# A change to a kernel

A Trainium2 kernel in raw Bass. Each change is traced through the code before it is run; then its result is given, and at the end why.

## The inputs

From the reference program:

~~~python
kernel_name = 'mk_conv_preact_d1_conv_nchw512_05ad7e'
_drawn_inputs = setup_inputs
def setup_inputs(seed: int = 0):
    np.random.seed(seed)
    _w = jnp.asarray
    def _rec_inputs():
        import jax
        import jax.numpy as jnp
        _gk = jax.random.key(seed)
        x = -8.268e-05 + 0.9999 * jax.random.normal(jax.random.fold_in(_gk, 1), (32, 512, 56, 56), jnp.float32)
        return x
    x = _rec_inputs()
    def _L0_conv_setup():
        import jax, jax.numpy as jnp
        import numpy as np
        IN_C = 512
        OUT_C = 512
        S = 1
        EPS = 1e-05
        key = jax.random.key(seed)
        k1, k2 = jax.random.split(key)
        x = jax.random.normal(k1, (32, IN_C, 56, 56), dtype=jnp.float32)
        conv = jax.random.normal(k2, (IN_C + (OUT_C - 1) * S, 1, 1), dtype=jnp.float32)
        gamma = jnp.ones((OUT_C,), dtype=jnp.float32)
        beta = jnp.zeros((OUT_C,), dtype=jnp.float32)
        return {'x': x, 'conv': conv, 'gamma': gamma, 'beta': beta}
    _L0_conv_all = _L0_conv_setup()
    _L0_conv_in = {k: v for k, v in _L0_conv_all.items() if k in ('conv', 'gamma', 'beta', )}
    del _L0_conv_all
    return {
        "x": x,
        "L0_conv_conv": _L0_conv_in["conv"],
        "L0_conv_gamma": _L0_conv_in["gamma"],
        "L0_conv_beta": _L0_conv_in["beta"],
    }
def setup_inputs(seed=0):
    import zlib
    import numpy as np
    out = dict(_drawn_inputs(seed))
    spreads = {'L0_conv_gamma': (1.0, 0.2), 'L0_conv_beta': (0.0, 0.1)}
    factors = {}
    for name, (base, spread) in spreads.items():
        noise = np.random.default_rng([zlib.crc32(name.encode()), seed]).standard_normal(out[name].shape)
        drawn = base * np.exp(spread * noise) if base else spread * noise
        out[name] = jnp.asarray(drawn.astype(out[name].dtype))
    for name, factor in factors.items():
        out[name] = (out[name] * factor).astype(out[name].dtype)
    return out
~~~

## The kernel

This version passes the check below. Parts that the changes do not touch are left out, as marked.

~~~python
from contextlib import ExitStack
import numpy as np
import concourse.bass as bass
from concourse import mybir
F32 = mybir.dt.float32
F16 = mybir.dt.float16
ALU = mybir.AluOpType
ACT = mybir.ActivationFunctionType
AX_X = mybir.AxisListType.X
P = 128
GROUPS = 32
GN_EPS = 1e-5
BN_EPS = 1e-5
G_SCALE = 64.0
W_MAX = 1024.0
SPILLED = (3, 6, 9, 12)
THREE = (1, 2, 3, 5, 6, 7, 9, 10, 11, 12)
LO_DVE = 2
THREE2 = (1, 4, 8, 11)
STORE_LAG = 4
def conv_block_kernel(nc, x, conv, gamma, beta, group_avg, out):
    B, C, S = x.shape
    CT = C // P
    NCH = 7
    N = S // NCH
    PAIRS = B // 2
    U = 2 * NCH
    WCOLS = (2 * CT - 1) * P
    DCOLS = (CT - 1) * P
    NBANK = 7
    TAPS = conv.shape[0]
    NSP = len(SPILLED)
    FORMED = [l for l in range(U) if l not in SPILLED]
    NF = len(FORMED)
    assert NF % 2 == 0 and FORMED[:2] == [0, 1]
    NT, NT2 = len(THREE), len(THREE2)
    CH = CT // 2
    YS = 2
    YT = NSP // YS
    SPLITS = 3
    assert NSP % YS == 0 and NT % 2 == 0 and set(SPILLED) <= set(THREE)
    def blocks_of(chunks, three):
        blocks = []
        for l in chunks:
            if l in three:
                blocks += [(l, "both", 0), (l, "both", 1), (l, "low", 0), (l, "high", 0), (l, "low", 1),
                           (l, "high", 1)]
            else:
                blocks += [(l, "whole", ot) for ot in range(CT)]
        first = [[b[0] for b in blocks].index(l) for l in chunks] + [len(blocks)]
        return blocks, first
    BLOCKS, FIRST = blocks_of(range(U), THREE)
    NB = len(BLOCKS)
    short = -NB % NBANK
    rounds = (NB + short) // NBANK
    BANK = [b for i in range(rounds)
            for b in range(NBANK - ((i + 1) * short // rounds - i * short // rounds))]
    assert len(BANK) == NB
    BLOCKS2, FIRST2 = blocks_of(FORMED, THREE2)
    NB2 = len(BLOCKS2)
    assert NB2 % (NBANK + 1) == 0 and set(THREE2) <= set(FORMED)
    SUMS = [(0, "low", 0), (2, "high", 0), (1, "low", 1), (3, "high", 1)]
    RESULTS = []
# ... lines 64 to 69 left out
    PLACE = {l: q + (U if offset else 0) for q, (l, offset) in enumerate(RESULTS)}
    RELEASE = [PLACE[FORMED[r - 2]] + 1 - 2 - (U if r < 2 else 0) for r in range(NF)]
# ... lines 72 to 74 left out
    y_scratch = nc.dram_tensor("y_scratch", (PAIRS, NSP, P, CT * N), F32, kind="Internal").ap()
# ... lines 76 to 78 left out
    with ExitStack() as ctx:
        def sb(name, shape, dt=F32):
            return ctx.enter_context(nc.sbuf_tensor(name, shape, dt))
        def sem(name):
            return ctx.enter_context(nc.semaphore(name))
        xbuf = sb("xbuf", [P, 2, CT, S])
        split = sb("split", [P, SPLITS, 2, CT + CH, N], F16)
        y_sb = sb("y_sb", [P, YS, CT, N])
        work = sb("work", [P, 5 * CT * N])
        hankel = work[:, 0:WCOLS]
        diffs = work[:, WCOLS:WCOLS + 2 * DCOLS].rearrange("p (a u) -> p a u", a=2)
        taps = work[:, WCOLS + 2 * DCOLS:WCOLS + 2 * DCOLS + TAPS]
        chunks = work[:, :].rearrange("p (i t n) -> p i t n", i=5, t=CT)
        y_tmp = chunks[:, 0]
        both_sb = chunks[:, 1].rearrange("p (a t) n -> p a t n", a=2)
        x_sum = chunks[:, 2].rearrange("p (a t) n -> p a t n", a=2)
        g2 = chunks[:, 0:2]
        r2 = chunks[:, 2:4]
        x_sum2 = chunks[:, 4].rearrange("p (a t) n -> p a t n", a=2)
        w_hi = sb("w_hi", [P, WCOLS], F16)
# ... lines 99 to 117 left out
        y_stats = sb("y_stats", [P, CT, NCH, 6])
# ... lines 119 to 130 left out
        banks = [ctx.enter_context(nc.psum_tensor(f"y_ps{i}", [P, 512], F32)) for i in range(NBANK)]
        stat_ps = ctx.enter_context(nc.psum_tensor("stat_ps", [P, 512], F32))
# ... lines 133 to 144 left out
        g_ready = sem("g_ready")
        hi_ready = sem("hi_ready")
        lo_ready = sem("lo_ready")
        lo1_ready = sem("lo1_ready")
        x_sum_ready = sem("x_sum_ready")
        sum_hi_ready = sem("sum_hi_ready")
        sum_lo_ready = sem("sum_lo_ready")
        y_done = sem("y_done")
        both_moved = sem("both_moved")
        y_summed = sem("y_summed")
        y_counted = sem("y_counted")
        y_out = [sem(f"y_out_{i}") for i in range(YS)]
        dve_link = sem("dve_link")
# ... lines 158 to 172 left out
        sum_ready = sem("sum_ready")
        out_done = [sem(f"out_done_{i}") for i in range(U)]
        block = ctx.enter_context(nc.Block())
        def cols(k):
            return slice(k * N, (k + 1) * N)
        @block.sync
        def _(sp):
            def at(view, i, base):
                return view[base] if type(i) is int else view[base:][i]
            def chunk(view, i, base, l):
                return at(view, i, base)[l // NCH][:, :, cols(l % NCH)]
            def load_x(i, base, l):
                h, k = l // NCH, l % NCH
                sp.dma_start(xbuf[:, h, :, cols(k)], chunk(x_v, i, base, l)).then_inc(x_in[h][k], 16)
            def store_y(i, base, l):
                spill = SPILLED.index(l)
                slot = spill % YS
                sp.wait_ge(y_summed, CT * (NT * (i + base) + THREE.index(l) + 1))
                sp.dma_start(at(y_v, i, base)[spill], y_sb[:, slot]).then_inc(y_out[slot], 16)
            for l in range(2):
                load_x(0, 0, l)
            sp.dma_start(taps, conv_rows).then_inc(conv_in, 16)
            sp.dma_start(hankel, hankel_src).then_inc(conv_in, 16)
            sp.dma_start(gavg[:, :], group_avg).then_inc(const_in, 16)
            with nc.allow_non_contiguous_dma(reason="two vectors of 512 values"):
                sp.dma_start(gam[:, :], gamma.rearrange("(t p) -> p t", p=P)).then_inc(const_in, 16)
                sp.dma_start(bet[:, :], beta.rearrange("(t p) -> p t", p=P)).then_inc(const_in, 16)
            for l in range(2, U):
                load_x(0, 0, l)
            def pair(i, base, first=False, last=False):
                for l in range(U):
                    lagged = (l - 2) % U
                    if lagged in SPILLED and not (first and l < 2):
                        store_y(i, base + (l - 2) // U, lagged)
                    sp.wait_ge(lo_ready, U * (i + base) + l + 1)
                    sp.wait_ge(lo1_ready, U * (i + base) + l + 1)
                    load_x(i, 0 if last else base + 1, l)
# ... lines 210 to 213 left out
            for l in range(U - 2, U):
                if l in SPILLED:
                    store_y(0, PAIRS - 1, l)
            def load_y(i, base, spill):
                sp.dma_start(y_sb[:, spill % YS], at(y_v, i, base)[spill]).then_inc(y_back[spill % YS], 16)
            for slot in range(YS):
                sp.wait_ge(y_out[slot], 16 * YT * PAIRS)
                sp.wait_ge(y_counted, CT * (U * (PAIRS - 1) + SPILLED[NSP - YS + slot] + 1))
                load_y(0, 0, slot)
            def store_out(i, base, q):
                l, offset = RESULTS[q]
                sp.wait_ge(sum_ready, U * (i + base) - 2 + q + 1)
                sp.dma_start(chunk(out_v, i, base + offset, l),
                             xbuf[:, l // NCH, :, cols(l % NCH)]).then_inc(out_done[l], 16)
            def reload_x(i, base, l):
                sp.wait_ge(out_done[l], 16 * (i + base))
                load_x(i, base, l)
            def pair2(i, base, first=False, last=False):
                for q in range(U):
                    if first and q < 2:
                        continue
                    store_out(i, base, q)
                    if RESULTS[q][0] in SPILLED:
                        spill = SPILLED.index(RESULTS[q][0]) + YS
                        if spill < NSP:
                            load_y(i, base, spill)
                        elif not last:
                            load_y(i, base + 1, spill - NSP)
                    if q >= STORE_LAG and not (first and q < STORE_LAG + 2):
                        l, offset = RESULTS[q - STORE_LAG]
                        if not (last and offset == 0):
                            reload_x(i, base + offset + 1, l)
                    if q < STORE_LAG and not first:
                        l, offset = RESULTS[q - STORE_LAG + U]
                        reload_x(i, base + offset, l)
# ... lines 249 to 257 left out
        def _(dve):
            v = nc.vector
            links = [0, 0]
            def link(ins):
                links[1] += 1
                ins.then_inc(dve_link, 1)
                dve.wait_ge(dve_link, links[0] + links[1])
# ... lines 265 to 270 left out
            def pass_wait(source):
                v.tensor_copy(fence[:, :], source)
# ... lines 273 to 277 left out
            def second_moments(image):
                dve.wait_ge(gm_ready, image + 1)
                link(v.tensor_copy(g_mean[:, :], stat_ps[:, 0:CT]))
                link(v.tensor_tensor(dev[:, :], x_mv[:, :, 0], g_mean[:, :], ALU.subtract))
                link(v.tensor_tensor(dev2[:, :], dev[:, :], dev[:, :], ALU.mult))
                v.tensor_tensor(g_e[:, :], x_mv[:, :, 1], dev2[:, :], ALU.add).then_inc(ge_ready, 1)
            def variance(image):
                dve.wait_ge(gv_ready, image + 1)
                v.tensor_scalar(g_var[:, :], stat_ps[:, CT:2 * CT], GN_EPS, None, ALU.add).then_inc(var_ready, 1)
# ... lines 287 to 291 left out
            def coefficients(image, h):
                dve.wait_ge(std_ready, image + 1)
                newton(g_r[:, :], g_t[:, :], g_var[:, :], g_std[:, :])
                link(v.scalar_tensor_tensor(coef[:, h, 0, :], g_r[:, :], G_SCALE, g_t[:, :], ALU.mult, ALU.mult))
                link(v.scalar_tensor_tensor(coef[:, h, 1, :], g_mean[:, :], -1.0, coef[:, h, 0, :],
                                            ALU.mult, ALU.mult))
                v.tensor_copy(coef_all[:, image], coef[:, h]).then_inc(coef_ready, 1)
            def make_lo(h, k, place, n):
                dve.wait_ge(hi_ready, n + 1)
                v.tensor_tensor(split[:, place, 1, 0:LO_DVE], xbuf[:, h, 0:LO_DVE, cols(k)],
                                split[:, place, 0, 0:LO_DVE],
                                ALU.subtract).then_inc(lo_ready, 1)
            def sum_y(j, l, first):
                t = THREE.index(l)
                y = y_sb[:, SPILLED.index(l) % YS] if l in SPILLED else y_tmp
                if l in SPILLED and not (first and SPILLED.index(l) < YS):
                    spill = SPILLED.index(l)
                    dve.wait_ge(y_out[spill % YS], 16 * (YT * j + spill // YS))
                if l not in SPILLED and not (first and l == 0):
                    dve.wait_ge(y_counted, CT * (U * j + l))
                for ot, kind, row in SUMS:
                    dve.wait_ge(both_moved, CH * (NT * j + t) + row + 1)
                    block = BLOCKS.index((l, kind, row))
                    dve.wait_ge(y_done, NB * j + block + 1)
                    v.tensor_tensor(y[:, ot, :], banks[BANK[block]][:, 0:N], both_sb[:, t % 2, row, :],
                                    ALU.add).then_inc(y_summed, 1)
            def count_y(j, l):
                if l in THREE:
                    y = y_sb[:, SPILLED.index(l) % YS] if l in SPILLED else y_tmp
                    for place, (ot, _, _) in enumerate(SUMS):
                        dve.wait_ge(y_summed, CT * (NT * j + THREE.index(l)) + place + 1)
                        v.bn_stats(y_stats[:, ot, l % NCH, :], y[:, ot, :]).then_inc(y_counted, 1)
                else:
                    for ot in range(CT):
                        block = FIRST[l] + ot
                        dve.wait_ge(y_done, NB * j + block + 1)
                        v.bn_stats(y_stats[:, ot, l % NCH, :],
                                   banks[BANK[block]][:, 0:N]).then_inc(y_counted, 1)
            def image_moments(image, n):
                dve.wait_ge(y_counted, CT * (n + 1))
                pass_wait(y_stats[:, 0, NCH - 1, 0:1])
                for ot in range(CT):
                    last = v.bn_aggr(y_mv1[:, ot, :], y_stats[:, ot, :, :].rearrange("p k s -> p (k s)"))
                link(last)
                return v.tensor_copy(y_mv[:, :, image, :], y_mv1[:, :, :])
            def set_up_kernel():
                dve.wait_ge(conv_in, 32)
                link(v.tensor_reduce(w_scale[:, 0:1], taps, AX_X, ALU.max, apply_absolute_value=True))
                link(v.tensor_scalar(w_scale[:, 0:1], w_scale[:, 0:1], 1e-15, 1.0 / W_MAX, ALU.max, ALU.mult))
# ... lines 341 to 361 left out
            coefficients(0, 0)
            links[0], links[1] = links[0] + links[1], 0
            prologue_links = links[0] - 1
            AHEAD = 11
            LAST = (NCH - 1 - AHEAD) % NCH
            PER_IMAGE = 1 + 3 + 4 + 2 + 1
            def pair(j, first=False, last=False):
                for l in range(U):
                    h, k = l // NCH, l % NCH
                    n = U * j + l
                    image = 2 * j + h
                    if k == 0:
                        links[0], links[1] = prologue_links + PER_IMAGE * image, int(first and h == 0)
                    counted = range(l + AHEAD, l + AHEAD + 1)
                    if first and l <= LAST:
                        left = U - NCH
                        counted = range(NCH + left * l // (LAST + 1), NCH + left * (l + 1) // (LAST + 1))
                    if first and l <= LAST:
                        make_lo(h, k, l % SPLITS, n)
                    for c in counted:
                        if not (last and c >= U):
                            stats = count_x(j + c // U, c % U)
                            if c % NCH == NCH - 1:
                                link(stats)
                                channel_moments(c % U // NCH)
                    ahead = not (last and h == 1)
                    behind = (l - 2) % U
                    if ahead and k == LAST + 3:
                        variance(image + 1)
                    if behind in THREE and not (first and l < 2):
                        sum_y(j + (l - 2) // U, behind, first and l >= 2)
                    if not (first and l <= LAST):
                        make_lo(h, k, l % SPLITS, n)
                    if not (first and l < 2):
                        count_y(j + (l - 2) // U, behind)
                    if ahead and k == LAST + 1:
                        second_moments(image + 1)
                    if ahead and k == LAST + 3:
                        coefficients(image + 1, 1 - h)
                        assert links[1] == PER_IMAGE
                    if k == 1 and not (first and h == 0):
                        image_moments(image - 1, n - 2)
            pair(0, first=True)
            with dve.Fori(1, PAIRS - 1) as j:
                pair(j)
            pair(PAIRS - 1, last=True)
            for l in range(U - 2, U):
                if l in THREE:
                    sum_y(PAIRS - 1, l, False)
                count_y(PAIRS - 1, l)
            links[0], links[1] = prologue_links + PER_IMAGE * (B - 1) + 1, 0
            link(image_moments(B - 1, U * PAIRS - 1))
            for ot in range(CT):
# ... lines 415 to 419 left out
            link(v.scalar_tensor_tensor(b_var[:, :], v_sum[:, :], 1.0 / B, m_mv[:, :, 1], ALU.mult, ALU.add))
            v.tensor_scalar(b_var[:, :], b_var[:, :], w_scale[:, 2:3], None, ALU.add).then_inc(bvar_ready, 1)
            def batch_coefficients():
                dve.wait_ge(bstd_ready, 1)
# ... lines 424 to 462 left out
            def pair2(j, first=False):
                for l in range(U):
                    done, offset = RESULTS[l]
                    if l in SPILLED:
                        add_spilled(j, l)
                        continue
                    r = FORMED.index(l)
                    if not (first and r < 2):
                        add_formed(j + offset, done)
                    make_lo2(NF * j + r, r % 2)
                    if first and r == 0:
                        batch_coefficients()
# ... lines 475 to 479 left out
        @block.gpsimd
        def _(pool):
            p = nc.gpsimd
            def pair(j, first=False):
                for l in range(U):
                    h, k, n = l // NCH, l % NCH, U * j + l
                    if l in THREE:
                        t = THREE.index(l)
                        pool.wait_ge(g_ready, n + 1)
                        if not (first and t < 2):
                            pool.wait_ge(sum_hi_ready, NT * j + t - 1)
                        p.tensor_tensor(x_sum[:, t % 2], xbuf[:, h, 0:CH, cols(k)], xbuf[:, h, CH:, cols(k)],
                                        ALU.add).then_inc(x_sum_ready, 1)
                        pool.wait_ge(sum_hi_ready, NT * j + t + 1)
                        p.tensor_tensor(split[:, l % SPLITS, 1, CT:], x_sum[:, t % 2],
                                        split[:, l % SPLITS, 0, CT:], ALU.subtract).then_inc(sum_lo_ready, 1)
                    pool.wait_ge(hi_ready, n + 1)
                    p.tensor_tensor(split[:, l % SPLITS, 1, LO_DVE:CT], xbuf[:, h, LO_DVE:, cols(k)],
                                    split[:, l % SPLITS, 0, LO_DVE:CT], ALU.subtract).then_inc(lo1_ready, 1)
            pool.wait_ge(w_ready, 1)
            pair(0, first=True)
            with pool.Fori(1, PAIRS) as j:
                pair(j)
            def pair2(j, first=False):
                for l in THREE2:
                    r, t = FORMED.index(l), THREE2.index(l)
                    pool.wait_ge(g2_ready, NF * j + r + 1)
                    if not (first and t < 2):
                        pool.wait_ge(sum_hi2_ready, NT2 * j + t - 1)
                    p.tensor_tensor(x_sum2[:, t % 2], g2[:, r % 2, 0:CH], g2[:, r % 2, CH:],
                                    ALU.add).then_inc(x_sum2_ready, 1)
                    pool.wait_ge(sum_hi2_ready, NT2 * j + t + 1)
                    p.tensor_tensor(split[:, r % 2, 1, CT:], x_sum2[:, t % 2], split[:, r % 2, 0, CT:],
                                    ALU.subtract).then_inc(sum_lo2_ready, 1)
            pair2(0, first=True)
            with pool.Fori(1, PAIRS) as j:
                pair2(j)
        @block.scalar
        def _(act):
            a = nc.scalar
            def std(image):
                act.wait_ge(var_ready, image + 1)
                a.activation(g_std[:, :], g_var[:, :], ACT.Sqrt).then_inc(std_ready, 1)
            def normalise(j, l):
                h, k = l // NCH, l % NCH
                if k == 0:
                    act.wait_ge(coef_ready, 2 * j + h + 1)
                for ct in range(CT):
                    last = a.activation(xbuf[:, h, ct, cols(k)], xbuf[:, h, ct, cols(k)], ACT.Identity,
                                        bias=coef[:, h, 1, ct:ct + 1], scale=coef[:, h, 0, ct:ct + 1])
                last.then_inc(g_ready, 1)
            def make_hi(j, l, first):
                h, k, n = l // NCH, l % NCH, U * j + l
                if l in THREE:
                    act.wait_ge(x_sum_ready, NT * j + THREE.index(l) + 1)
                if l >= SPLITS:
                    act.wait_ge(y_done, NB * j + FIRST[l - SPLITS + 1])
                elif not first:
                    before = max(c for c in range(U) if c % SPLITS == l)
                    act.wait_ge(y_done, NB * (j - 1) + FIRST[before + 1])
                if l in THREE:
                    a.copy(split[:, l % SPLITS, 0, CT:], x_sum[:, THREE.index(l) % 2]).then_inc(sum_hi_ready, 1)
                act.wait_ge(g_ready, n + 1)
                a.copy(split[:, l % SPLITS, 0, 0:CT], xbuf[:, h, :, cols(k)]).then_inc(hi_ready, 1)
            def move_both(j, l, reused):
                t = THREE.index(l)
                if reused:
                    act.wait_ge(y_summed, CT * (NT * j + t - 1))
                for row in range(CH):
                    block = BLOCKS.index((l, "both", row))
                    act.wait_ge(y_done, NB * j + block + 1)
                    a.copy(both_sb[:, t % 2, row, :], banks[BANK[block]][:, 0:N]).then_inc(both_moved, 1)
            std(0)
            normalise(0, 0)
            def pair(j, first=False, last=False):
                for l in range(U):
                    if (l - 2) % U in THREE and not (first and l < 2):
                        move_both(j + (l - 2) // U, (l - 2) % U, not (first and THREE.index((l - 2) % U) < 2))
                    make_hi(j, l, first)
                    ahead = not (last and l >= NCH)
                    if l % NCH == 5 and ahead:
                        std(2 * j + l // NCH + 1)
                    if not (last and l == U - 1):
                        normalise(j + (l + 1) // U, (l + 1) % U)
            pair(0, first=True)
            with act.Fori(1, PAIRS - 1) as j:
                pair(j)
            pair(PAIRS - 1, last=True)
            for l in range(U - 2, U):
                if l in THREE:
                    move_both(PAIRS - 1, l, True)
            def fetch_coefficients(image, h):
                a.copy(coef[:, h], coef_all[:, image]).then_inc(coef2_ready, 1)
            def normalise2(j, l):
                h, k, r = l // NCH, l % NCH, FORMED.index(l)
                act.wait_ge(x_in[h][k], 16 * (PAIRS + j + 1))
                for ct in range(CT):
                    last = a.activation(g2[:, r % 2, ct, :], xbuf[:, h, ct, cols(k)], ACT.Identity,
                                        bias=coef[:, h, 1, ct:ct + 1], scale=coef[:, h, 0, ct:ct + 1])
                last.then_inc(g2_ready, 1)
# ... lines 580 to 596 left out
                    tiles, func = [(ot, BLOCKS2.index((l, "both", row))) for ot, _, row in SUMS], ACT.Identity
                else:
                    tiles, func = [(ot, BLOCKS2.index((l, "whole", ot))) for ot in range(CT)], ACT.Relu
# ... lines 600 to 603 left out
            def pair2(j, first=False):
                for l in FORMED:
                    h, r = l // NCH, FORMED.index(l)
                    if r == 0 or FORMED[r - 1] // NCH != h:
                        fetch_coefficients(2 * j + h, h)
                        act.wait_ge(coef2_ready, 2 * j + h + 1)
                    n = NF * j + r
                    if not (first and r < 2):
                        act.wait_ge(lo2_ready, n - 1)
                    normalise2(j, l)
                    if first and r == 2:
                        act.wait_ge(bn_ready, 1)
                    if not (first and r < 2):
                        done, offset = RESULTS[l]
                        relu(j + offset, done, first and r < 4)
                    make_hi2(j, l, first)
                    if first and r == 0:
                        act.wait_ge(bvar_ready, 1)
                        a.activation(b_std[:, :], b_var[:, :], ACT.Sqrt).then_inc(bstd_ready, 1)
            act.wait_ge(y_done, NB * PAIRS)
            act.wait_ge(y_counted, CT * U * PAIRS)
            pair2(0, first=True)
            with act.Fori(1, PAIRS) as j:
                pair2(j)
# ... lines 628 to 630 left out
        def _(pe):
            t = nc.tensor
            def group_means(image):
                pe.wait_ge(mv_ready, image + 1)
                t.matmul(stat_ps[:, 0:CT], gavg[:, :], x_mv[:, :, 0], start=True, stop=True).then_inc(gm_ready, 1)
            def group_variances(image):
                pe.wait_ge(ge_ready, image + 1)
                t.matmul(stat_ps[:, CT:2 * CT], gavg[:, :], g_e[:, :], start=True, stop=True).then_inc(gv_ready, 1)
            def form(ps, place, ot):
                for ct in range(CT):
                    tile = slice((ct + ot) * P, (ct + ot + 1) * P)
                    hi, lo = split[:, place, 0, ct, :], split[:, place, 1, ct, :]
                    t.matmul(ps, w_hi[:, tile], hi, start=(ct == 0), stop=False)
                    t.matmul(ps, w_hi[:, tile], lo, start=False, stop=False)
                    last = t.matmul(ps, w_lo[:, tile], hi, start=False, stop=(ct == CT - 1))
                return last
            def form_half(ps, place, kind, row):
                if kind == "both":
                    base, w = CT, [(w[:, CH * P:]) for w in (w_hi, w_lo)]
                else:
                    side = int(kind == "high")
                    base, w = side * CH, [w[:, side] for w in (d_hi, d_lo)]
                for c in range(CH):
                    tile = slice((c + row) * P, (c + row + 1) * P)
                    hi, lo = split[:, place, 0, base + c, :], split[:, place, 1, base + c, :]
                    t.matmul(ps, w[0][:, tile], hi, start=(c == 0), stop=False)
                    t.matmul(ps, w[0][:, tile], lo, start=False, stop=False)
                    last = t.matmul(ps, w[1][:, tile], hi, start=False, stop=(c == CH - 1))
                return last
            def products(j, l, first, next_image):
                pe.wait_ge(lo_ready, U * j + l + 1)
                pe.wait_ge(lo1_ready, U * j + l + 1)
                if l in THREE:
                    pe.wait_ge(sum_lo_ready, NT * j + THREE.index(l) + 1)
                for block in range(FIRST[l], FIRST[l + 1]):
                    if block == FIRST[l] + 2 and next_image is not None:
                        group_variances(next_image)
                    earlier = [b for b in range(block) if BANK[b] == BANK[block]]
                    before = [b for b in range(NB) if BANK[b] == BANK[block]]
                    if earlier:
                        bank_free(j, earlier[-1])
                    elif not first:
                        bank_free(j - 1, before[-1])
                    _, kind, row = BLOCKS[block]
                    ps = banks[BANK[block]][:, 0:N]
                    place = l % SPLITS
                    mm = form(ps, place, row) if kind == "whole" else form_half(ps, place, kind, row)
                    mm.then_inc(y_done, 1)
            def bank_free(j, block):
                l, kind, row = BLOCKS[block]
                if kind == "whole":
                    pe.wait_ge(y_counted, CT * (U * j + l) + row + 1)
                elif kind == "both":
                    pe.wait_ge(both_moved, CH * (NT * j + THREE.index(l)) + row + 1)
                else:
                    place = [(kind, row) == (k, r) for _, k, r in SUMS].index(True)
                    pe.wait_ge(y_summed, CT * (NT * j + THREE.index(l)) + place + 1)
            def products2(j, r, first):
                pe.wait_ge(lo2_ready, NF * j + r + 1)
                if FORMED[r] in THREE2:
                    pe.wait_ge(sum_lo2_ready, NT2 * j + THREE2.index(FORMED[r]) + 1)
                for block in range(FIRST2[r], FIRST2[r + 1]):
                    if block >= len(banks2):
                        bank2_free(j, block - len(banks2))
                    elif not first:
                        bank2_free(j - 1, block - len(banks2) + NB2)
                    _, kind, row = BLOCKS2[block]
                    ps = banks2[block % len(banks2)][:, 0:N]
                    mm = form(ps, r % 2, row) if kind == "whole" else form_half(ps, r % 2, kind, row)
                    mm.then_inc(y2_done, 1)
            def bank2_free(j, block):
                l, kind, row = BLOCKS2[block]
                tiles = CT * (NF * j + FORMED.index(l))
                if kind == "whole":
                    pe.wait_ge(relu_ready, tiles + row + 1)
                elif kind == "both":
                    pe.wait_ge(relu_ready, tiles + 1 + max(p for p, s in enumerate(SUMS) if s[2] == row))
                else:
                    place = [(kind, row) == (k, r) for _, k, r in SUMS].index(True)
                    pe.wait_ge(bn_summed, CT * (NT2 * j + THREE2.index(l)) + place + 1)
            pe.wait_ge(const_in, 48)
            group_means(0)
            group_variances(0)
            pe.wait_ge(w_ready, 1)
            def pair(j, first=False, last=False):
                for l in range(U):
                    h, k = l // NCH, l % NCH
                    if k == 2 and not (last and h == 1):
                        group_means(2 * j + h + 1)
                    products(j, l, first, 2 * j + h + 1 if k == 3 and not (last and h == 1) else None)
            pair(0, first=True)
            with pe.Fori(1, PAIRS - 1) as j:
                pair(j)
            pair(PAIRS - 1, last=True)
            pe.wait_ge(y_counted, CT * U * PAIRS)
            def pair2(j, first=False):
                for r in range(NF):
                    products2(j, r, first)
# ... lines 729 to 731 left out
def kernel(x, L0_conv_conv, L0_conv_gamma, L0_conv_beta):
    import concourse.bacc as bacc
    from concourse.bass_utils import run_bass_kernel_spmd
    B, C, H, W = x.shape
# ... lines 736 to 745 left out
    aps = [nc.dram_tensor(n, a.shape, F32, kind="ExternalInput").ap() for n, a in arrays.items()]
    out = nc.dram_tensor("out", (B, C, H * W), F32, kind="ExternalOutput").ap()
# ... lines 748 to 751 left out
~~~

## The check

Each version is built for the chip and then run in the instruction-level simulator with its race detector on. The run must end, and the outputs must be finite and agree with the reference within bounds. A version can fail by a data race, a semaphore race, a deadlock, NaN or inf, wrong values, a read of memory that it has not written, or a refusal by the build. The simulator fills memory that was never written with NaN and refuses most reads of bytes that still belong to an earlier tile.

## Change 1, to the kernel above

~~~diff
--- before.py
+++ after.py
@@ -14,9 +14,9 @@
 G_SCALE = 64.0
 W_MAX = 1024.0
 SPILLED = (3, 6, 9, 12)
-THREE = (1, 2, 3, 5, 6, 7, 9, 10, 11, 12)
 LO_DVE = 2
 THREE2 = (1, 4, 8, 11)
+AHEAD = 12
 STORE_LAG = 4
 def conv_block_kernel(nc, x, conv, gamma, beta, group_avg, out):
     B, C, S = x.shape
@@ -33,12 +33,13 @@
     FORMED = [l for l in range(U) if l not in SPILLED]
     NF = len(FORMED)
     assert NF % 2 == 0 and FORMED[:2] == [0, 1]
-    NT, NT2 = len(THREE), len(THREE2)
+    NT2 = len(THREE2)
     CH = CT // 2
     YS = 2
     YT = NSP // YS
     SPLITS = 3
-    assert NSP % YS == 0 and NT % 2 == 0 and set(SPILLED) <= set(THREE)
+    LAST = (NCH - 1 - AHEAD) % NCH
+    assert NSP % YS == 0 and 2 * CH * U % NBANK == 0
     def blocks_of(chunks, three):
         blocks = []
         for l in chunks:
@@ -49,13 +50,6 @@
                 blocks += [(l, "whole", ot) for ot in range(CT)]
         first = [[b[0] for b in blocks].index(l) for l in chunks] + [len(blocks)]
         return blocks, first
-    BLOCKS, FIRST = blocks_of(range(U), THREE)
-    NB = len(BLOCKS)
-    short = -NB % NBANK
-    rounds = (NB + short) // NBANK
-    BANK = [b for i in range(rounds)
-            for b in range(NBANK - ((i + 1) * short // rounds - i * short // rounds))]
-    assert len(BANK) == NB
     BLOCKS2, FIRST2 = blocks_of(FORMED, THREE2)
     NB2 = len(BLOCKS2)
     assert NB2 % (NBANK + 1) == 0 and set(THREE2) <= set(FORMED)
@@ -89,9 +83,7 @@
         diffs = work[:, WCOLS:WCOLS + 2 * DCOLS].rearrange("p (a u) -> p a u", a=2)
         taps = work[:, WCOLS + 2 * DCOLS:WCOLS + 2 * DCOLS + TAPS]
         chunks = work[:, :].rearrange("p (i t n) -> p i t n", i=5, t=CT)
-        y_tmp = chunks[:, 0]
-        both_sb = chunks[:, 1].rearrange("p (a t) n -> p a t n", a=2)
-        x_sum = chunks[:, 2].rearrange("p (a t) n -> p a t n", a=2)
+        x_sum = chunks[:, 4].rearrange("p (a t) n -> p a t n", a=2)
         g2 = chunks[:, 0:2]
         r2 = chunks[:, 2:4]
         x_sum2 = chunks[:, 4].rearrange("p (a t) n -> p a t n", a=2)
@@ -149,9 +141,10 @@
         x_sum_ready = sem("x_sum_ready")
         sum_hi_ready = sem("sum_hi_ready")
         sum_lo_ready = sem("sum_lo_ready")
+        both_done = sem("both_done")
+        seeded = sem("seeded")
         y_done = sem("y_done")
-        both_moved = sem("both_moved")
-        y_summed = sem("y_summed")
+        y_moved = sem("y_moved")
         y_counted = sem("y_counted")
         y_out = [sem(f"y_out_{i}") for i in range(YS)]
         dve_link = sem("dve_link")
@@ -173,6 +166,9 @@
         sum_ready = sem("sum_ready")
         out_done = [sem(f"out_done_{i}") for i in range(U)]
         block = ctx.enter_context(nc.Block())
+        ORDER = [0, 2, 1, 3]
+        def bank(l, place):
+            return banks[(CT * l + place) % NBANK]
         def cols(k):
             return slice(k * N, (k + 1) * N)
         @block.sync
@@ -187,7 +183,7 @@
             def store_y(i, base, l):
                 spill = SPILLED.index(l)
                 slot = spill % YS
-                sp.wait_ge(y_summed, CT * (NT * (i + base) + THREE.index(l) + 1))
+                sp.wait_ge(y_moved, CT * (NSP * (i + base) + spill + 1))
                 sp.dma_start(at(y_v, i, base)[spill], y_sb[:, slot]).then_inc(y_out[slot], 16)
             for l in range(2):
                 load_x(0, 0, l)
@@ -218,7 +214,6 @@
                 sp.dma_start(y_sb[:, spill % YS], at(y_v, i, base)[spill]).then_inc(y_back[spill % YS], 16)
             for slot in range(YS):
                 sp.wait_ge(y_out[slot], 16 * YT * PAIRS)
-                sp.wait_ge(y_counted, CT * (U * (PAIRS - 1) + SPILLED[NSP - YS + slot] + 1))
                 load_y(0, 0, slot)
             def store_out(i, base, q):
                 l, offset = RESULTS[q]
@@ -301,32 +296,14 @@
                 v.tensor_tensor(split[:, place, 1, 0:LO_DVE], xbuf[:, h, 0:LO_DVE, cols(k)],
                                 split[:, place, 0, 0:LO_DVE],
                                 ALU.subtract).then_inc(lo_ready, 1)
-            def sum_y(j, l, first):
-                t = THREE.index(l)
-                y = y_sb[:, SPILLED.index(l) % YS] if l in SPILLED else y_tmp
-                if l in SPILLED and not (first and SPILLED.index(l) < YS):
-                    spill = SPILLED.index(l)
-                    dve.wait_ge(y_out[spill % YS], 16 * (YT * j + spill // YS))
-                if l not in SPILLED and not (first and l == 0):
-                    dve.wait_ge(y_counted, CT * (U * j + l))
-                for ot, kind, row in SUMS:
-                    dve.wait_ge(both_moved, CH * (NT * j + t) + row + 1)
-                    block = BLOCKS.index((l, kind, row))
-                    dve.wait_ge(y_done, NB * j + block + 1)
-                    v.tensor_tensor(y[:, ot, :], banks[BANK[block]][:, 0:N], both_sb[:, t % 2, row, :],
-                                    ALU.add).then_inc(y_summed, 1)
-            def count_y(j, l):
-                if l in THREE:
-                    y = y_sb[:, SPILLED.index(l) % YS] if l in SPILLED else y_tmp
-                    for place, (ot, _, _) in enumerate(SUMS):
-                        dve.wait_ge(y_summed, CT * (NT * j + THREE.index(l)) + place + 1)
-                        v.bn_stats(y_stats[:, ot, l % NCH, :], y[:, ot, :]).then_inc(y_counted, 1)
-                else:
-                    for ot in range(CT):
-                        block = FIRST[l] + ot
-                        dve.wait_ge(y_done, NB * j + block + 1)
-                        v.bn_stats(y_stats[:, ot, l % NCH, :],
-                                   banks[BANK[block]][:, 0:N]).then_inc(y_counted, 1)
+            def count_y(j, l, rows):
+                for place in range(2 * rows[0], 2 * rows[-1] + 2):
+                    ot, tile = ORDER[place], CT * (U * j + l) + place
+                    ps = bank(l, place)[:, 0:N]
+                    dve.wait_ge(y_done, tile + 1)
+                    if l in SPILLED:
+                        v.tensor_copy(y_sb[:, SPILLED.index(l) % YS, ot, :], ps).then_inc(y_moved, 1)
+                    v.bn_stats(y_stats[:, ot, l % NCH, :], ps).then_inc(y_counted, 1)
             def image_moments(image, n):
                 dve.wait_ge(y_counted, CT * (n + 1))
                 pass_wait(y_stats[:, 0, NCH - 1, 0:1])
@@ -362,8 +339,6 @@
             coefficients(0, 0)
             links[0], links[1] = links[0] + links[1], 0
             prologue_links = links[0] - 1
-            AHEAD = 11
-            LAST = (NCH - 1 - AHEAD) % NCH
             PER_IMAGE = 1 + 3 + 4 + 2 + 1
             def pair(j, first=False, last=False):
                 for l in range(U):
@@ -388,12 +363,15 @@
                     behind = (l - 2) % U
                     if ahead and k == LAST + 3:
                         variance(image + 1)
-                    if behind in THREE and not (first and l < 2):
-                        sum_y(j + (l - 2) // U, behind, first and l >= 2)
+                    if not (first and l < 2):
+                        if behind in SPILLED and not (first and SPILLED.index(behind) < YS):
+                            spill = SPILLED.index(behind)
+                            dve.wait_ge(y_out[spill % YS], 16 * (YT * (j + (l - 2) // U) + spill // YS))
+                        count_y(j + (l - 2) // U, behind, [0])
                     if not (first and l <= LAST):
                         make_lo(h, k, l % SPLITS, n)
                     if not (first and l < 2):
-                        count_y(j + (l - 2) // U, behind)
+                        count_y(j + (l - 2) // U, behind, [1])
                     if ahead and k == LAST + 1:
                         second_moments(image + 1)
                     if ahead and k == LAST + 3:
@@ -406,9 +384,7 @@
                 pair(j)
             pair(PAIRS - 1, last=True)
             for l in range(U - 2, U):
-                if l in THREE:
-                    sum_y(PAIRS - 1, l, False)
-                count_y(PAIRS - 1, l)
+                count_y(PAIRS - 1, l, range(CH))
             links[0], links[1] = prologue_links + PER_IMAGE * (B - 1) + 1, 0
             link(image_moments(B - 1, U * PAIRS - 1))
             for ot in range(CT):
@@ -480,26 +456,31 @@
         @block.gpsimd
         def _(pool):
             p = nc.gpsimd
-            def pair(j, first=False):
+            def sum_x(j, l, first):
+                n = U * j + l
+                pool.wait_ge(g_ready, n + 1)
+                if not (first and l < 2):
+                    pool.wait_ge(sum_hi_ready, n - 1)
+                    pool.wait_ge(sum_lo_ready, n - 1)
+                p.tensor_tensor(x_sum[:, l % 2], xbuf[:, l // NCH, 0:CH, cols(l % NCH)],
+                                xbuf[:, l // NCH, CH:, cols(l % NCH)], ALU.add).then_inc(x_sum_ready, 1)
+            def pair(j, first=False, last=False):
                 for l in range(U):
                     h, k, n = l // NCH, l % NCH, U * j + l
-                    if l in THREE:
-                        t = THREE.index(l)
-                        pool.wait_ge(g_ready, n + 1)
-                        if not (first and t < 2):
-                            pool.wait_ge(sum_hi_ready, NT * j + t - 1)
-                        p.tensor_tensor(x_sum[:, t % 2], xbuf[:, h, 0:CH, cols(k)], xbuf[:, h, CH:, cols(k)],
-                                        ALU.add).then_inc(x_sum_ready, 1)
-                        pool.wait_ge(sum_hi_ready, NT * j + t + 1)
-                        p.tensor_tensor(split[:, l % SPLITS, 1, CT:], x_sum[:, t % 2],
-                                        split[:, l % SPLITS, 0, CT:], ALU.subtract).then_inc(sum_lo_ready, 1)
+                    if not (last and l == U - 1):
+                        sum_x(j + (l + 1) // U, (l + 1) % U, first and l + 1 < U)
+                    pool.wait_ge(sum_hi_ready, n + 1)
+                    p.tensor_tensor(split[:, l % SPLITS, 1, CT:], x_sum[:, l % 2],
+                                    split[:, l % SPLITS, 0, CT:], ALU.subtract).then_inc(sum_lo_ready, 1)
                     pool.wait_ge(hi_ready, n + 1)
                     p.tensor_tensor(split[:, l % SPLITS, 1, LO_DVE:CT], xbuf[:, h, LO_DVE:, cols(k)],
                                     split[:, l % SPLITS, 0, LO_DVE:CT], ALU.subtract).then_inc(lo1_ready, 1)
             pool.wait_ge(w_ready, 1)
+            sum_x(0, 0, True)
             pair(0, first=True)
-            with pool.Fori(1, PAIRS) as j:
+            with pool.Fori(1, PAIRS - 1) as j:
                 pair(j)
+            pair(PAIRS - 1, last=True)
             def pair2(j, first=False):
                 for l in THREE2:
                     r, t = FORMED.index(l), THREE2.index(l)
@@ -528,46 +509,44 @@
                     last = a.activation(xbuf[:, h, ct, cols(k)], xbuf[:, h, ct, cols(k)], ACT.Identity,
                                         bias=coef[:, h, 1, ct:ct + 1], scale=coef[:, h, 0, ct:ct + 1])
                 last.then_inc(g_ready, 1)
-            def make_hi(j, l, first):
-                h, k, n = l // NCH, l % NCH, U * j + l
-                if l in THREE:
-                    act.wait_ge(x_sum_ready, NT * j + THREE.index(l) + 1)
+            def make_sum_hi(j, l, first):
+                act.wait_ge(x_sum_ready, U * j + l + 1)
                 if l >= SPLITS:
-                    act.wait_ge(y_done, NB * j + FIRST[l - SPLITS + 1])
+                    act.wait_ge(y_done, CT * (U * j + l - SPLITS + 1))
                 elif not first:
                     before = max(c for c in range(U) if c % SPLITS == l)
-                    act.wait_ge(y_done, NB * (j - 1) + FIRST[before + 1])
-                if l in THREE:
-                    a.copy(split[:, l % SPLITS, 0, CT:], x_sum[:, THREE.index(l) % 2]).then_inc(sum_hi_ready, 1)
-                act.wait_ge(g_ready, n + 1)
-                a.copy(split[:, l % SPLITS, 0, 0:CT], xbuf[:, h, :, cols(k)]).then_inc(hi_ready, 1)
-            def move_both(j, l, reused):
-                t = THREE.index(l)
-                if reused:
-                    act.wait_ge(y_summed, CT * (NT * j + t - 1))
-                for row in range(CH):
-                    block = BLOCKS.index((l, "both", row))
-                    act.wait_ge(y_done, NB * j + block + 1)
-                    a.copy(both_sb[:, t % 2, row, :], banks[BANK[block]][:, 0:N]).then_inc(both_moved, 1)
+                    act.wait_ge(y_done, CT * (U * (j - 1) + before + 1))
+                a.copy(split[:, l % SPLITS, 0, CT:], x_sum[:, l % 2]).then_inc(sum_hi_ready, 1)
+            def make_hi(j, l):
+                act.wait_ge(g_ready, U * j + l + 1)
+                a.copy(split[:, l % SPLITS, 0, 0:CT], xbuf[:, l // NCH, :, cols(l % NCH)]).then_inc(hi_ready, 1)
+            def seed(j, l, row, first=False):
+                tile = CT * (U * j + l) + 2 * row
+                act.wait_ge(both_done, CH * (U * j + l) + row + 1)
+                if not (first and CT * l + 2 * row + 1 < NBANK):
+                    act.wait_ge(y_counted, tile + 2 - NBANK)
+                a.copy(bank(l, 2 * row + 1)[:, 0:N], bank(l, 2 * row)[:, 0:N]).then_inc(seeded, 1)
             std(0)
             normalise(0, 0)
+            normalise(0, 1)
             def pair(j, first=False, last=False):
                 for l in range(U):
-                    if (l - 2) % U in THREE and not (first and l < 2):
-                        move_both(j + (l - 2) // U, (l - 2) % U, not (first and THREE.index((l - 2) % U) < 2))
-                    make_hi(j, l, first)
-                    ahead = not (last and l >= NCH)
-                    if l % NCH == 5 and ahead:
+                    make_sum_hi(j, l, first)
+                    if not (first and l < 2):
+                        seed(j + (l - 2) // U, (l - 2) % U, 1, first)
+                    make_hi(j, l)
+                    if not (first and l < 1):
+                        seed(j + (l - 1) // U, (l - 1) % U, 0, first)
+                    if l % NCH == LAST + 3 and not (last and l >= NCH):
                         std(2 * j + l // NCH + 1)
-                    if not (last and l == U - 1):
-                        normalise(j + (l + 1) // U, (l + 1) % U)
+                    if not (last and l >= U - 2):
+                        normalise(j + (l + 2) // U, (l + 2) % U)
             pair(0, first=True)
             with act.Fori(1, PAIRS - 1) as j:
                 pair(j)
             pair(PAIRS - 1, last=True)
-            for l in range(U - 2, U):
-                if l in THREE:
-                    move_both(PAIRS - 1, l, True)
+            for l, row in ((U - 2, 1), (U - 1, 0), (U - 1, 1)):
+                seed(PAIRS - 1, l, row)
             def fetch_coefficients(image, h):
                 a.copy(coef[:, h], coef_all[:, image]).then_inc(coef2_ready, 1)
             def normalise2(j, l):
@@ -620,8 +599,7 @@
                     if first and r == 0:
                         act.wait_ge(bvar_ready, 1)
                         a.activation(b_std[:, :], b_var[:, :], ACT.Sqrt).then_inc(bstd_ready, 1)
-            act.wait_ge(y_done, NB * PAIRS)
-            act.wait_ge(y_counted, CT * U * PAIRS)
+            act.wait_ge(y_done, CT * U * PAIRS)
             pair2(0, first=True)
             with act.Fori(1, PAIRS) as j:
                 pair2(j)
@@ -644,7 +622,7 @@
                     t.matmul(ps, w_hi[:, tile], lo, start=False, stop=False)
                     last = t.matmul(ps, w_lo[:, tile], hi, start=False, stop=(ct == CT - 1))
                 return last
-            def form_half(ps, place, kind, row):
+            def form_half(ps, place, kind, row, add=False):
                 if kind == "both":
                     base, w = CT, [(w[:, CH * P:]) for w in (w_hi, w_lo)]
                 else:
@@ -653,38 +631,25 @@
                 for c in range(CH):
                     tile = slice((c + row) * P, (c + row + 1) * P)
                     hi, lo = split[:, place, 0, base + c, :], split[:, place, 1, base + c, :]
-                    t.matmul(ps, w[0][:, tile], hi, start=(c == 0), stop=False)
-                    t.matmul(ps, w[0][:, tile], lo, start=False, stop=False)
-                    last = t.matmul(ps, w[1][:, tile], hi, start=False, stop=(c == CH - 1))
+                    t.matmul(ps, w[0][:, tile], hi, start=(c == 0 and not add), stop=False, skip_group_check=add)
+                    t.matmul(ps, w[0][:, tile], lo, start=False, stop=False, skip_group_check=add)
+                    last = t.matmul(ps, w[1][:, tile], hi, start=False, stop=(c == CH - 1), skip_group_check=add)
                 return last
-            def products(j, l, first, next_image):
-                pe.wait_ge(lo_ready, U * j + l + 1)
-                pe.wait_ge(lo1_ready, U * j + l + 1)
-                if l in THREE:
-                    pe.wait_ge(sum_lo_ready, NT * j + THREE.index(l) + 1)
-                for block in range(FIRST[l], FIRST[l + 1]):
-                    if block == FIRST[l] + 2 and next_image is not None:
-                        group_variances(next_image)
-                    earlier = [b for b in range(block) if BANK[b] == BANK[block]]
-                    before = [b for b in range(NB) if BANK[b] == BANK[block]]
-                    if earlier:
-                        bank_free(j, earlier[-1])
-                    elif not first:
-                        bank_free(j - 1, before[-1])
-                    _, kind, row = BLOCKS[block]
-                    ps = banks[BANK[block]][:, 0:N]
-                    place = l % SPLITS
-                    mm = form(ps, place, row) if kind == "whole" else form_half(ps, place, kind, row)
-                    mm.then_inc(y_done, 1)
-            def bank_free(j, block):
-                l, kind, row = BLOCKS[block]
-                if kind == "whole":
-                    pe.wait_ge(y_counted, CT * (U * j + l) + row + 1)
-                elif kind == "both":
-                    pe.wait_ge(both_moved, CH * (NT * j + THREE.index(l)) + row + 1)
-                else:
-                    place = [(kind, row) == (k, r) for _, k, r in SUMS].index(True)
-                    pe.wait_ge(y_summed, CT * (NT * j + THREE.index(l)) + place + 1)
+            def both(j, l, row, first):
+                n = U * j + l
+                if row == 0:
+                    pe.wait_ge(sum_lo_ready, n + 1)
+                if not (first and CT * l + 2 * row < NBANK):
+                    pe.wait_ge(y_counted, CT * n + 2 * row + 1 - NBANK)
+                form_half(bank(l, 2 * row)[:, 0:N], l % SPLITS, "both", row).then_inc(both_done, 1)
+            def low_and_high(j, l, row):
+                n = U * j + l
+                if row == 0:
+                    pe.wait_ge(lo_ready, n + 1)
+                    pe.wait_ge(lo1_ready, n + 1)
+                pe.wait_ge(seeded, CH * n + row + 1)
+                for i, kind in enumerate(("low", "high")):
+                    form_half(bank(l, 2 * row + i)[:, 0:N], l % SPLITS, kind, row, add=True).then_inc(y_done, 1)
             def products2(j, r, first):
                 pe.wait_ge(lo2_ready, NF * j + r + 1)
                 if FORMED[r] in THREE2:
@@ -712,12 +677,23 @@
             group_means(0)
             group_variances(0)
             pe.wait_ge(w_ready, 1)
+            for ps in banks:
+                t.matmul(ps[:, 0:N], w_hi[:, 0:P], w_hi[:, 0:N], start=True, stop=True)
             def pair(j, first=False, last=False):
                 for l in range(U):
                     h, k = l // NCH, l % NCH
-                    if k == 2 and not (last and h == 1):
-                        group_means(2 * j + h + 1)
-                    products(j, l, first, 2 * j + h + 1 if k == 3 and not (last and h == 1) else None)
+                    ahead = not (last and h == 1)
+                    for row in range(CH):
+                        if row + 1 < CH:
+                            both(j, l, row + 1, first)
+                        elif not (last and l == U - 1):
+                            both(j + (l + 1) // U, (l + 1) % U, 0, first and l + 1 < U)
+                        if k == LAST and row == 0 and ahead:
+                            group_means(2 * j + h + 1)
+                        if k == LAST + 1 and row == 1 and ahead:
+                            group_variances(2 * j + h + 1)
+                        low_and_high(j, l, row)
+            both(0, 0, 0, True)
             pair(0, first=True)
             with pe.Fori(1, PAIRS - 1) as j:
                 pair(j)
~~~

### Trace

1. The diff, in its order.
 - Constants: `THREE` goes and `AHEAD = 12` arrives, so with NCH = 7, LAST = (6 - 12) % 7 = 1. `BLOCKS`, `FIRST` and `BANK` are removed.
 - Buffers: `y_tmp` and `both_sb` go; `x_sum` moves to `chunks[:, 4]`.
 - Semaphores: `both_done`, `seeded` and `y_moved` are new; `both_moved` and `y_summed` go. `bank(l, place)` is `banks[(CT * l + place) % NBANK]`.
 - Sync: `store_y` waits on `y_moved`, and one `y_counted` wait before `load_y` goes.
 - DVE: `sum_y` goes; `count_y` reads finished sums from PSUM, in two halves.
 - Pool: `sum_x` runs one chunk ahead, for every chunk.
 - ACT: `make_sum_hi` is split off from `make_hi`, and `seed` appears; normalise runs two chunks ahead; the final `y_counted` wait goes.
 - PE: seven priming matmuls, `both`, and `low_and_high` with start False.

2. Space and operands. N = 3136/7 = 448, CT = 4, and chunk 4 of `work` starts at column 7168. Hankel takes 896 columns, diffs 768 and taps 1023, ending at 2687, so the new `x_sum` is clear of them. The priming matmul reads `w_hi[:, 0:448]`, inside 896 columns, and gives 448 fp32 columns, inside one bank. `seed` is a ScalarE copy from fp32 PSUM to fp32 PSUM, legal for that engine.

3. Does `high` really add onto the seeded data? The Trainium skill's PSUM page says engine writes leave `has_written` alone, and a matmul without first_mm adds where the bit is set. Priming sets columns 0..447 in all seven banks after `w_ready`; each later `both` with start=True clears and resets the same columns. So the bits are set at each seed. The first seed waits for `both_done`, posted behind priming on PE. The addition holds.

4. Bank reuse. Tile t = 4n + place sits in bank t % 7; 56 tiles per pair is 8 × 7, so the map continues across pairs. `both` waits `y_counted` >= t - 6, which frees tile t-7. `seed` writes tile+1 and waits tile+2-7, again exactly the former user. For t = 8, bank 1, the wait is 2, so tile 1 has been counted. No gap here.

5. `x_sum` slots and xbuf. `sum_x` for n waits `sum_hi_ready` and `sum_lo_ready` >= n-1, freeing chunk n-2. The xbuf reload waits `lo1_ready`, which Pool posts after both its sum and its subtraction for that chunk. Closed.

6. First trips, for a hang.
 - ACT l=0: sum_hi(0), hi(0), normalise 2.
 - ACT l=1: sum_hi(1), hi(1), seed(0, row 0), normalise 3.
 - ACT l=2: sum_hi(2), seed(0, row 1), hi(2), seed(1, row 0).
 - ACT l=3: make_sum_hi waits `y_done` >= 4. PE's `low_and_high(0,0,1)` needs `seeded` >= 2, issued at ACT l=2. It advances; then seed(1, row 1) waits `both_done` 4 and `y_counted` 1, both reachable.

7. The moments chain. DVE finishes channel moments at l=1. PE runs group_means at k=1, row 0, and group_variances at k=2, row 1, after `both(3, row 0)`, tile 12, which needs `y_counted` >= 6. DVE supplies that at l=3 before its variance wait at l=4. ACT's std sits at l=4, and coefficients come before normalise of chunk 7 at l=5. No cycle in this stretch.

8. A middle trip, l=8: make_sum_hi(8) waits `y_done` >= 4·(8-3+1) = 24, chunk 5 finished. The last seed of chunk 5 is issued at l=7. Within a pair the split slot was last held three chunks earlier, while its row 1 seed is issued two steps after the chunk, so the wait is covered.

9. The pair boundary. U = 14 is not a multiple of SPLITS = 3, so the distance is not three there. For l=0 with first False, `before = max(c for c in range(U) if c % SPLITS == l)` gives 12. For j=1, `act.wait_ge(y_done, CT * (U * (j - 1) + before + 1))` is `y_done` >= 52. Which seeds has ACT issued by then? At l=13 of pair 0 it issued seed(11, row 1) and seed(12, row 0), number 25. Seed(12, row 1), number 26, belongs to step l=0 of pair 1: `seed(j + (l - 2) // U, (l - 2) % U, 1, first)`, and it stands after `make_sum_hi(j, l, first)`.

10. Can `y_done` reach 52 without seed 26? PE's `low_and_high(0, 12, 1)` does `pe.wait_ge(seeded, CH * n + row + 1)` = 24 + 1 + 1 = 26 before its two `y_done` increments. Up to `low_and_high(0, 12, 0)` the total is 48 + 2 = 50. Nothing else increments `y_done` or `seeded`. ACT's sequence holds the wait for 52 ahead of seed 26, and PE holds the wait for 26 ahead of increments 51 and 52. The two wait on each other.

11. Does another path open the cycle? The wait in make_sum_hi is unconditional for l=0 in any pair after the first, and `seed` is only called on ACT. The tail seeds come after all pairs. The same shape recurs at l=1: before = 13, asking for 56 while seed(13, row 1) is still behind. In the replaced code PE needed no ACT step behind this wait to reach its count: `move_both` stood ahead of `make_hi`, and it was PE's bank release rather than a seed.

12. Remaining places. `store_y` waits for four `y_moved` per spill, matching count_y. The spilled y_sb reuse waits `y_out` before the first half. In the copy-then-bn_stats pair, both reads precede the `y_counted` post on VectorE's FIFO. The lines of count_x and channel_moments are left out and do not bear on the cycle.

13. Weighing: data, banks and accumulation bits close for pair 0. The fault in steps 9 and 10 holds on every schedule, at the start of pair 1, with `y_done` stuck at 50 and `seeded` at 25. A hang is expected, with no earlier fault found on the printed lines.

Verdict before the run: it deadlocks (chance of passing: 3 in 100).

### Result

The version deadlocked.

~~~text
DeadlockException: Deadlock detected!
simulate(): machine quiescent with 44 timeline(s) still parked — deadlock:
  core 0 I-1117: parked on SemWait { wait: SyncWait { sync_type: semaphore, id: 125, ant_name: Some("hi_ready"), wait_mode: sem_ge_reg, wait_value: None, wait_reg: Some("DVE_tmp_1114") }, receive_overhead_ns: 7 }
  core 0 I-2468: parked on SemWait { wait: SyncWait { sync_type: semaphore, id: 129, ant_name: Some("sum_hi_ready"), wait_mode: sem_ge_reg, wait_value: None, wait_reg: Some("Pool_tmp_2465") }, receive_overhead_ns: 35 }
  core 0 I-3017: parked on SemWait { wait: SyncWait { sync_type: semaphore, id: 133, ant_name: Some("y_done"), wait_mode: sem_ge_reg, wait_value: None, wait_reg: Some("Activation_tmp_3014") }, receive_overhead_ns: 8 }
  core 0 I-4780: parked on SemWait { wait: SyncWait { sync_type: semaphore, id: 132, ant_name: Some("seeded"), wait_mode: sem_ge_imm, wait_value: Some(26), wait_reg: None }, receive_overhead_ns: 29 }
[cut]
~~~

## Trying a fix

Steps 9 and 10 found this fault. The message's `seeded` 26 is PE's; ACT's parked `y_done` prints only a register, which step 9 puts at 52. DVE's `hi_ready` and Pool's `sum_hi_ready` starve behind ACT. Row 1 seeds must precede `make_sum_hi`; that also cures step 11.

~~~diff
--- before.py
+++ after.py
@@ -532,7 +532,7 @@
             def pair(j, first=False, last=False):
                 for l in range(U):
-                    make_sum_hi(j, l, first)
                     if not (first and l < 2):
                         seed(j + (l - 2) // U, (l - 2) % U, 1, first)
+                    make_sum_hi(j, l, first)
                     make_hi(j, l)
                     if not (first and l < 1):
~~~

Seed 26 now precedes the wait for 52, and seed 28 the wait for 56. Seed 26 needs `both_done` 26 and `y_counted` 45; seed 28 needs 28 and 49. PE and DVE reach all four without the next `make_sum_hi`. PE's `both` for chunk 14 needs only the split made at l=0. Counts and buffers are unchanged. The remaining risk is a second fault hidden by the early hang, in later pairs or in left-out second-pass lines. Chance of passing: 84 in 100.

The patched version failed with a data race.

~~~text
RaceCondition: Single-core race (core 0)
WRITE(y_sb) without proper synchronization with prior op READ(y_sb) that updates y_out_1 to 496, but this WRITE only waited on y_out_1 >= 480. The prior op is SDMA packets on HWDGE queue of SP (qSPDynamicHW) engines 0,1,2,3,4,5,6,7,8,9,10,11,12,13,14,15 (#298 on engine 0).
Prior Instruction I-333 :  SP DMACopy wait:S[y_moved]>=248 out=[dt.float32@y_scratch_set+13991936:[[1792, 128], [1, 1792]]] in=[dt.float32@y_sb_set+1792:[[3584, 128], [1, 1792]]] queue=qSPDynamicHW mode=Copy oob_is_err=True cce_op=AluOpType.bypass single_packet=False ant_dge_precooked=True  update:S[y_out_1]+=16
Current Instruction I-1881 : DVE TensorCopy wait:S[y_done]>=889 out=[dt.float32@y_sb_set+1792:[[3584, 128], [1, 448]]] in=[dt.float32@y_ps6_set:[[512, 128], [1, 448]]]  update:S[y_moved]++1
~~~

### A second try, on top of the first

The first fault is gone; the run now reaches the last pair and shows one that the hang hid. The message's `y_done` >= 889 is tile 888 = 4·222, and 222 = 14·15 + 12: chunk 12 of pair 15, `SPILLED` index 3, slot 1. I-333, with `y_moved` >= 248 = 4·(4·15 + 1 + 1), stores index 1, chunk 6, from that slot and raises `y_out_1` to 496. Only chunk 6's own wait, 16·(2·15) = 480, came before. The removed `sum_y` held the `y_out` wait inside itself; change 1 moved it into `pair`, while the tail loop calls `count_y(PAIRS - 1, l, range(CH))` bare, so the copy may overwrite bytes still being read. Chunk 12 needs 496 first. Every `count_y` in `pair` that opens a spilled chunk has its wait, so the tail alone needs one.

~~~diff
--- before.py
+++ after.py
@@ -385,4 +385,7 @@
             pair(PAIRS - 1, last=True)
             for l in range(U - 2, U):
+                if l in SPILLED:
+                    spill = SPILLED.index(l)
+                    dve.wait_ge(y_out[spill % YS], 16 * (YT * (PAIRS - 1) + spill // YS))
                 count_y(PAIRS - 1, l, range(CH))
             links[0], links[1] = prologue_links + PER_IMAGE * (B - 1) + 1, 0
~~~

For l=12 the new wait is `y_out_1` >= 16·(30 + 1) = 496, the increment that the message names. Chunk 6's store needs only `y_moved` 248, which DVE has posted long before its tail, so no cycle arises; chunk 13 adds no wait. The final reloads of `y_sb` already wait for every store. What remains is the unseen second pass, its reuse of `work` and banks, and the numerical comparison. Chance of passing: 86 in 100.

The patched version passed the check.

The run confirms that both faults are gone under this check; the patched version was not run on a chip. It cures both. The swap is needed only at l=0 and l=1 of pairs after the first; at the other steps that issue a row 1 seed, the `sum_hi` copy now stands behind it. The second wait could also sit inside `count_y`. `both` for chunk 14 also waits `y_counted` >= 50. "Every `count_y` in `pair`": the first trip's chunks 3 and 6 have no wait and need none.

## Why change 1 failed

By the code's waits, an engine must not hold a wait ahead of an increment that the waited-for engine needs in order to reach the count waited for; an increment that it needs only after that count may stand behind the wait. Before the change `move_both` stood ahead of `make_hi`, so nothing that PE needed to reach the slot wait's count stood behind that wait. A chip would hang as well (not run).

The second rule: a compute instruction may overwrite a buffer that a DMA reads only when its engine knows that DMA complete, here by a wait for the DMA's completion count. `sum_y` carried this wait to every caller, the tail included.

The trace in hindsight. The forecast of a deadlock was right, by the right cause: steps 9 and 10 decided it. Once the seed moved ahead, the recurrence at l=1 in step 11 was passed too.

Step 12 is false for one caller: "The spilled y_sb reuse waits `y_out` before the first half". That wait stood only inside `pair`; the final loop calls `count_y(PAIRS - 1, l, range(CH))` for the spilled chunk 12 without it. The deadlock came first and hid this race, which the first try's run then showed. The patched version has the wait in the tail as well.

To carry over. When an engine gains a step that another engine waits for, check that no wait whose count depends on that step stands ahead of it. Check this at the loop boundary as well, where the reuse distance changes if the chunk count is no multiple of the slot count. When a wait sits at a call site, check that the tail's calls have it too.
